# A change to a kernel

A Trainium2 kernel in Tile for eight cores. Each change is traced through the code before it is run; then its result is given, and at the end why.

## The inputs

From the reference program:

~~~python
kernel_name = 'mk_macaron_d1_jaxref_r4_5c4b86'
~~~

The reference program's inputs, by name, type and shape, before any split over the cores:

~~~text
L0_attn_x: bfloat16 [2, 2048, 256]
L0_attn_W_dq: bfloat16 [256, 64]
L0_attn_W_uq: bfloat16 [64, 256]
L0_attn_W_dkv: bfloat16 [256, 64]
L0_attn_W_uk: bfloat16 [64, 256]
L0_attn_W_uv: bfloat16 [64, 256]
L0_attn_W_o: bfloat16 [256, 256]
L0_ffn_wqkv: bfloat16 [2, 256, 1536]
L0_ffn_q_scale: bfloat16 [2, 64]
L0_ffn_k_scale: bfloat16 [2, 64]
L0_ffn_wo: bfloat16 [2, 512, 256]
L0_ffn_ln_g: bfloat16 [2, 256]
L0_ffn_ln_b: bfloat16 [2, 256]
L0_ffn_w1: bfloat16 [2, 256, 1364]
L0_ffn_b1: bfloat16 [2, 1364]
L0_ffn_w2: bfloat16 [2, 682, 256]
L0_ffn_b2: bfloat16 [2, 256]
~~~

## The kernel

This version passes the check below.

~~~python
import ml_dtypes
import numpy as np
import concourse.bass as bass
from concourse import mybir
A = mybir.ActivationFunctionType
O = mybir.AluOpType
X = mybir.AxisListType.X
F16 = mybir.dt.float16
F32 = mybir.dt.float32
BF = mybir.dt.bfloat16
GROUP = [list(range(8))]
T = 512
HALO = 128
NEG = -1.0e30
MSC = 64.0
def input_shard_spec():
    return {
        "L0_attn_x": ("core_a", ("core_b", "hbm"), None),
        "L0_attn_W_uq": (None, ("core_a", "core_b", "hbm")),
        "L0_attn_W_uk": (None, ("core_a", "core_b", "hbm")),
        "L0_attn_W_uv": (None, ("core_a", "core_b", "hbm")),
    }
def _tables():
    half = np.arange(32, dtype=np.float64) * 2
    inv = 1.0 / 10000.0 ** (half / 64)
    base = (half + 0.4 * 64) / (1.4 * 64)
    pos = np.arange(-HALO, T, dtype=np.float64)
    ang = pos[None] * inv[:, None]
    sc = base[:, None] ** ((pos[None] - 192) / 64)
    cq, sq = 8.0 * np.cos(ang) * sc, 8.0 * np.sin(ang) * sc
    ck, sk = np.cos(ang) / sc, np.sin(ang) / sc
    rep = lambda t: np.tile(t, (4, 1))
    rope = np.stack([rep(cq), rep(sq), rep(ck), rep(sk)], 1).astype(np.float32)
    eye = np.eye(128)
    kk, qq = np.arange(128)[:, None], np.arange(128)[None]
    tri = np.where(kk <= qq, 0.0, NEG)
    blk = np.kron(np.eye(4), np.ones((32, 32)))
    kbias = np.zeros((128, 1))
    kbias[16::32] = MSC
    mats = np.concatenate([m.astype(np.float64) for m in (eye, eye - 1 / 256, -np.ones((128, 128)) / 256, np.ones((128, 128)) / 256, blk, -eye / MSC, tri.T, tri, kbias)], 1)
    return rope.astype(np.float16), mats.astype(ml_dtypes.bfloat16)
class Net:
    def __init__(self, tc, ins, outs, P, PS):
        self.turns = {}
        self.pre = None
        self.tc, self.nc, self.ins, self.outs, self.P, self.PS = tc, tc.nc, ins, outs, P, PS
    def turn(self, key, n):
        c = self.turns.get(key, 0)
        self.turns[key] = c + 1
        return c % n
    def big(self, dt=F32, shape=None):
        t = f"big{self.turn('big', self.nbig)}"
        return self.PS.tile(shape or [128, 2, 512], dt, name=t, tag=t, bufs=1)
    def one(self, dt=F32, shape=None):
        t = f"one{self.turn('one', self.none)}"
        return self.PS.tile(shape or [128, 512], dt, name=t, tag=t, bufs=1)
    def tmp(self, shape, dt, tag, bufs=2):
        t = f"{tag}_{self.turn(tag, bufs)}"
        return self.P.tile(shape, dt, name=t, tag=t, bufs=1)
    def keep(self, shape, dt, name):
        return self.P.tile(shape, dt, name=name, tag=name, bufs=1)
    def warm(self, out, n):
        for _ in range(n):
            self.nc.tensor.matmul(out, self.eyeb, self.matb[:, 0:out.shape[-1]], start=True, stop=True, skip_group_check=True)
    def after(self, inst, prev, why):
        self.tc.add_manual_dep(inst.ins, prev.ins.name, mybir.DependencyInfo(mybir.DependencyClass.NoSync, mybir.DependencyReason.DATA), reason=why)
    def setup(self):
        nc, ins, keep = self.nc, self.ins, self.keep
        rope, mats = _tables()
        nc.scalar.preload_act_table_set("natural_log_exp_and_others")
        self.slot = (nc.gpsimd.partition_id() + 7) % 8
        xin = keep([128, 4, 256], BF, "xin")
        nc.sync.dma_start(out=xin[:], in_=ins["L0_attn_x"].rearrange("a (p t) d -> p (a t) d", p=128))
        self.xin = xin
        matb = keep([128, 1025], BF, "matb")
        mats_d = nc.inline_tensor(mats)
        nc.scalar.dma_start(out=matb[:], in_=mats_d[:, :])
        self.matb = matb
        mat = lambda i: matb[:, 128 * i:128 * i + 128]
        self.eyeb, self.cen, self.mcen, self.var1, self.blk, self.meye = [mat(i) for i in range(6)]
        self.triq, self.trik = mat(6), mat(7)
        self.tri2 = matb[:, None, 768:1024].rearrange("p a (b c) -> p a b c", b=2).to_broadcast([128, 2, 2, 128])
        self.raw, self.wqkv, self.wqk = [], [], []
        wsrc = [ins["L0_ffn_wqkv"][l].rearrange("(k p) f -> p k f", p=128) for l in range(2)]
        self.raw = [self.tmp([128, 2, 1024], BF, "raw", 2) for l in range(2)]
        self.wqkv = [keep([128, 2, 512], BF, f"wv{l}") for l in range(2)]
        nc.sync.dma_start(out=self.raw[0][:], in_=wsrc[0][:, :, 0:1024])
        rows = keep([48, 128], BF, "rows")
        nc.gpsimd.memset(rows[:], 0.0)
        for n, r in (("L0_ffn_q_scale", 0), ("L0_ffn_k_scale", 4)):
            nc.gpsimd.dma_start(out=rows[r:r + 4, :].rearrange("r (j d) -> r j d", j=4), in_=ins[n].rearrange("l (h d) -> (l h) d", h=2)[:, None, :].to_broadcast([4, 4, 32]))
        for n, r in (("L0_ffn_ln_g", 8), ("L0_ffn_ln_b", 12), ("L0_ffn_b2", 16)):
            nc.gpsimd.dma_start(out=rows[r:r + 4, :], in_=ins[n].rearrange("l (k p) -> (l k) p", p=128))
        b1d = ins["L0_ffn_b1"]
        for l in range(2):
            for g in range(2):
                nc.gpsimd.dma_start(out=rows[20 + 11 * l + 5 * g:25 + 11 * l + 5 * g, :], in_=b1d[l, 682 * g:682 * g + 640].rearrange("(c p) -> c p", p=128))
            nc.gpsimd.dma_start(out=rows[30 + 11 * l:31 + 11 * l, :].rearrange("r (g f) -> r g f", g=2)[:, :, 0:42], in_=b1d[l:l + 1, :].rearrange("l (g f) -> l g f", g=2)[:, :, 640:682])
        ropef = keep([128, 4, HALO + T], F16, "ropef")
        rope_d = nc.inline_tensor(rope)
        nc.scalar.dma_start(out=ropef[:], in_=rope_d[:, :, :])
        self.ropef = ropef
        cst = keep([128, 5], F32, "cst")
        flag_d = nc.inline_tensor(np.ascontiguousarray(np.broadcast_to(np.array([[0, 1], [1, 1], [1, 1], [1, 0], [0, 1], [1, 1], [1, 1], [1, 0]], np.float32)[:, None, :], (8, 128, 2))))
        pid = nc.scalar.partition_id()
        nc.scalar.dma_start(out=cst[:, 3:5], in_=flag_d[bass.ds(pid, 1), :, :].rearrange("a p f -> p (a f)"))
        nc.vector.memset(cst[:, 1:2], 1e-5)
        nc.vector.memset(cst[:, 2:3], 1e-30)
        self.kbias, self.eps, self.tiny, self.flag, self.next = [cst[:, i:i + 1] for i in range(5)]
        nc.scalar.dma_start(out=self.wqkv[0][:], in_=wsrc[0][:, :, 1024:1536])
        self.wo = [keep([128, 4, 256], BF, f"wo{l}") for l in range(2)]
        self.w2 = [keep([128, 6, 256], BF, f"w2{l}") for l in range(2)]
        self.w1, self.b1, self.w1b = [None, None], [None, None], [None, None]
        self.wqk, self.tab, self.tah = [None, None], [None, None], [None, None]
        self.load_ff(0, nc.sync)
        nc.sync.dma_start(out=self.raw[1][:], in_=wsrc[1][:, :, 0:1024])
        nc.scalar.dma_start(out=self.wqkv[1][:], in_=wsrc[1][:, :, 1024:1536])
        eye16 = keep([128, 128], F16, "eye16")
        nc.vector.tensor_copy(eye16[:], self.eyeb)
        self.eye16 = eye16[:]
        nc.vector.tensor_copy(cst[:, 0:1], matb[:, 1024:1025])
        self.x16 = keep([128, 2, 1 + HALO + T], F16, "x16")
        self.xm16 = keep([128, 2, 1 + T], F16, "xm16")
        self.r32 = keep([128, 2, T], F32, "r32")
        self.x32 = keep([128, 2, T], F32, "x32")
        self.QK = [keep([128, 2, 2, HALO + T], F16, f"QK{p}") for p in range(2)]
        self.vA = keep([128, 5, 8, 65], F16, "vA")
        nc.vector.memset(self.vA[:, 1:5, :, 64:65], 1.0)
        nc.vector.tensor_copy(self.vA[:, 0, :, 64:65], self.flag[:, None, :].to_broadcast([128, 8, 1]))
        self.hT = keep([128, 6, T], F16, "hT")
        nc.gpsimd.memset(self.hT[:, 5, :], 0.0)
        self.rls = keep([128, 16, 2, 4], F32, "rls")
        self.onesb = keep([128, 1], BF, "onesb")
        nc.vector.memset(self.onesb[:], 1.0)
        self.load_x()
        self.cols = keep([128, 48], F32, "cols")
        self.colb = keep([128, 48], BF, "colb")
        tp = self.one(BF, [128, 48])
        nc.tensor.transpose(tp[:], rows[:], self.eyeb[0:48, 0:48])
        nc.vector.tensor_copy(self.cols[:], tp[:])
        nc.vector.tensor_copy(self.colb[:], tp[:])
        self.b2 = lambda l, k: self.cols[:, 16 + 2 * l + k:17 + 2 * l + k]
        self.prep_qk(0)
    def prep_qk(self, l):
        nc, keep = self.nc, self.keep
        wp = keep([128, 2, 2, 2, 2, 128], BF, f"wqk{l}")
        for two in range(2):
            nc.vector.tensor_copy(wp[:].rearrange("p k w q t (h d) -> p (k w q) t h d", h=4)[:, :, two, :, :],
                                  self.raw[l][:].rearrange("p k (w h t d) -> p (k w) h t d", w=4, h=4, t=2)[:, :, :, two, :])
        eng = nc.vector
        tab = keep([128, 2, 2, 2, T], F16, f"tab{l}")
        tah = keep([128, 2, 2, HALO], F16, f"tah{l}")
        for t in range(2):
            for h in range(2):
                cq, ck = self.cols[:, 2 * l + h:2 * l + h + 1], self.cols[:, 4 + 2 * l + h:5 + 2 * l + h]
                eng.tensor_scalar(tab[:, t, h, 0, :], self.ropef[:, t, HALO:], cq, None, op0=O.mult)
                eng.tensor_scalar(tab[:, t, h, 1, :], self.ropef[:, 2 + t, HALO:], ck, None, op0=O.mult)
                eng.tensor_scalar(tah[:, t, h, :], self.ropef[:, 2 + t, 0:HALO], ck, None, op0=O.mult)
        self.wqk[l], self.tab[l], self.tah[l] = wp, tab, tah
    def load_ff(self, l, eng):
        nc, ins = self.nc, self.ins
        self.w1b[l] = self.tmp([128, 2, 1364], BF, "w1b", 1)
        eng.dma_start(out=self.w1b[l][:], in_=ins["L0_ffn_w1"][l].rearrange("(k p) f -> p k f", p=128))
        eng.dma_start(out=self.wo[l][:], in_=ins["L0_ffn_wo"][l].rearrange("(k p) f -> p k f", p=128))
        nc.gpsimd.memset(self.w2[l][:, 5, :], 0.0)
        eng.dma_start(out=self.w2[l][:, 0:5, :], in_=ins["L0_ffn_w2"][l, 0:640].rearrange("(k p) f -> p k f", p=128))
        eng.dma_start(out=self.w2[l][0:42, 5, :], in_=ins["L0_ffn_w2"][l, 640:682])
    def prep_ff(self, l):
        nc, keep, w1b = self.nc, self.keep, self.w1b[l]
        w1 = keep([128, 2, 11, 128], F16, f"w1s{l}")
        w1p = keep([128, 2, 128], BF, f"w1p{l}")
        nc.gpsimd.memset(w1p[:], 0.0)
        for g in range(2):
            nc.gpsimd.tensor_copy(w1p[:, :, 64 * g:64 * g + 42], w1b[:, :, 682 * g + 640:682 * g + 682])
        for k in range(2):
            lg = self.cols[:, 8 + 2 * l + k:9 + 2 * l + k]
            nc.vector.tensor_scalar(w1[:, k, 0:10, :].rearrange("p (g c) f -> p g (c f)", g=2), w1b[:, k, :].rearrange("p (g f) -> p g f", g=2)[:, :, 0:640], lg, None, op0=O.mult)
            nc.vector.tensor_scalar(w1[:, k, 10, :], w1p[:, k, :], lg, None, op0=O.mult)
        pb = self.one()
        for c in range(11):
            for k in range(2):
                if c < 10:
                    o = 128 * c if c < 5 else 682 + 128 * (c - 5)
                    lh = w1b[:, k, o:o + 128]
                else:
                    lh = w1p[:, k, :]
                nc.tensor.matmul(pb[:, c:c + 1], lh, self.colb[:, 12 + 2 * l + k:13 + 2 * l + k], start=(k == 0), stop=(k == 1))
        b1 = keep([128, 11], F32, f"b1{l}")
        nc.vector.tensor_tensor(b1[:], pb[:, 0:11], self.cols[:, 20 + 11 * l:31 + 11 * l], op=O.add)
        self.w1[l], self.b1[l] = w1, b1
    def load_mla(self):
        nc, ins, keep = self.nc, self.ins, self.keep
        wd = keep([128, 2, 128], BF, "wd")
        nc.sync.dma_start(out=wd[:, :, 0:64], in_=ins["L0_attn_W_dq"].rearrange("(k p) f -> p k f", p=128))
        nc.sync.dma_start(out=wd[:, :, 64:128], in_=ins["L0_attn_W_dkv"].rearrange("(k p) f -> p k f", p=128))
        wu = keep([128, 2, 64], BF, "wu")
        wuv = keep([128, 2, 32], BF, "wuv")
        nc.gpsimd.memset(wu[:], 0.0)
        nc.gpsimd.memset(wuv[:], 0.0)
        for h in range(2):
            nc.sync.dma_start(out=wu[0:64, h, 32 * h:32 * h + 16], in_=ins["L0_attn_W_uq"][:, 16 * h:16 * h + 16])
        nc.sync.dma_start(out=wu[64:128, 0, :].rearrange("p (h d) -> p h d", h=2)[:, :, 0:16], in_=ins["L0_attn_W_uk"].rearrange("p (h d) -> p h d", h=2))
        nc.sync.dma_start(out=wuv[64:128, :, 0:16], in_=ins["L0_attn_W_uv"].rearrange("p (h d) -> p h d", h=2))
        nc.gpsimd.tensor_scalar(wu[0:64], wu[0:64], 0.25, None, op0=O.mult)
        woA = keep([128, 2, 256], BF, "woA")
        nc.sync.dma_start(out=woA[:], in_=ins["L0_attn_W_o"].rearrange("(k p) f -> p k f", p=128))
        eye32 = keep([128, 128], F32, "eye32")
        nc.gpsimd.tensor_copy(eye32[:], self.eyeb)
        self.wd, self.wu, self.wuv, self.woA, self.eye32 = wd, wu, wuv, woA, eye32[:]
    def norm(self, src, w):
        nc = self.nc
        xc = self.big()[:, :, 0:w]
        for k in range(2):
            nc.tensor.matmul(xc[:, k, :], self.cen, src(k), start=True, stop=False)
            nc.tensor.matmul(xc[:, k, :], self.mcen, src(1 - k), start=False, stop=True)
        sq = self.tmp([128, 2, w], BF, "sq")
        nc.scalar.activation(sq[:], xc, A.Square)
        va = self.one(shape=[128, w])
        self.warm(va[:], 3)
        for k in range(2):
            nc.tensor.matmul(va[:], self.var1, sq[:, k, :], start=(k == 0), stop=(k == 1))
        rs = self.tmp([128, w], F32, "rs", 3)
        ln = nc.scalar.activation(rs[:], va[:], A.Ln, bias=self.eps)
        if self.pre is not None:
            self.after(ln, self.pre, "table set ahead of the norm")
        last = nc.scalar.activation(rs[:], rs[:], A.Exp, scale=-0.5)
        return xc, rs, last
    def normed(self, src, out, w):
        xc, rs, last = self.norm(src, w)
        self.nc.vector.tensor_tensor(out, xc, rs[:, None, :].to_broadcast([128, 2, w]), op=O.mult)
        return last
    def halo_exchange(self):
        nc, tc = self.nc, self.tc
        send = self.tmp([128, 2, 129], F16, "hsend")
        nc.vector.tensor_scalar(send[:], self.r32[:, :, T - 129:T], self.next, None, op0=O.mult)
        ev = self.tmp([128, 8, 2, 129], F16, "hev", 1)
        with tc.collective(replica_groups=GROUP, shared_outs=[ev[:]], sems=1) as cc:
            (recv,) = cc.sems
            cc.remote_dma_broadcast_einops(ev[:], send[:], remote_sem=recv, repeat="R p k f -> S p R k f")
            cc.wait_inc(recv, 16, acquire=[ev[:]])
        self.recv = nc.gpsimd.tensor_copy(self.x16[:, :, 0:129], ev[:, bass.ds(self.slot, 1), :, :].rearrange("p a k f -> p (a k) f"))
    def col_exchange(self):
        nc, tc = self.nc, self.tc
        send = self.tmp([128, 2], F16, "csend")
        nc.vector.tensor_scalar(send[:], self.r32[:, 1, T - 1:T].to_broadcast([128, 2]), self.next, None, op0=O.mult)
        ev = self.tmp([128, 8, 2], F16, "cev")
        with tc.collective(replica_groups=GROUP, shared_outs=[ev[:]], sems=1) as cc:
            (recv,) = cc.sems
            cc.remote_dma_broadcast_einops(ev[:], send[:], remote_sem=recv, repeat="R p f -> S p R f")
            cc.wait_inc(recv, 16, acquire=[ev[:]])
        nc.gpsimd.tensor_copy(self.xm16[:, 1, 0:1], ev[:, bass.ds(self.slot, 1), 0:1].rearrange("p a f -> p (a f)"))
    def rope(self, ps, w, cos, sin, dst):
        nc = self.nc
        raw = self.tmp([128, 2, w], F16, "rawqk", 3)
        nc.scalar.activation(raw[:], ps, A.Copy, scale=0.0625)
        sq = self.tmp([128, 2, w], BF, "sq")
        nc.vector.tensor_tensor(sq[:], raw[:], raw[:], op=O.mult)
        ss = self.one(shape=[128, w])
        self.warm(ss[:], 2)
        for h in range(2):
            nc.tensor.matmul(ss[:], self.blk, sq[:, h, :], start=(h == 0), stop=(h == 1))
        m1 = self.tmp([128, 2, w], F16, "m1", 1)
        m2 = self.tmp([128, 2, w], F16, "m2", 1)
        rot = self.tmp([128, 2, w], F16, "qn", 3)
        v = lambda t: t[:].rearrange("p h (g n) -> p h g n", g=2)
        nc.vector.tensor_tensor(v(m1), v(raw), cos, op=O.mult)
        nc.vector.tensor_tensor(v(m2), v(raw), sin, op=O.mult)
        nc.vector.tensor_tensor(rot[:, 0, :], m1[:, 0, :], m2[:, 1, :], op=O.subtract)
        nc.vector.tensor_tensor(rot[:, 1, :], m1[:, 1, :], m2[:, 0, :], op=O.add)
        rn = self.tmp([128, w], F32, "rs", 3)
        ln = nc.scalar.activation(rn[:], ss[:], A.Ln, bias=self.tiny)
        if self.pre is not None:
            self.after(ln, self.pre, "table set ahead of the norm")
        nc.scalar.activation(rn[:], rn[:], A.Exp, scale=-0.5)
        nc.vector.tensor_scalar(rn[:], rn[:], 16e12, None, op0=O.min)
        dst(v(rot), rn[:].rearrange("p (g n) -> p g n", g=2))
    def qk_w(self, l, which, p, half, k):
        return self.wqk[l][:, k, which, p, half, :]
    def xcols(self, k, lo, n):
        c = 129 + lo - k
        return self.x16[:, k, c:c + n]
    def proj(self, l, p, hf):
        nc, o = self.nc, 256 * hf
        ps = self.big()
        for h in range(2):
            for qk in range(2):
                for k in range(2):
                    nc.tensor.matmul(ps[:, h, 256 * qk:256 * qk + 256], self.qk_w(l, qk, p, h, k), self.xcols(k, o, 256), start=(k == 0), stop=(k == 1))
        tab = self.tab[l]
        def dst(rot, rn):
            if p == 0 or hf == 1:
                fin = nc.gpsimd.tensor_tensor(self.QK[p][:, :, :, HALO + o:HALO + o + 256], rot, rn[:, None, :, :].to_broadcast([128, 2, 2, 256]), op=O.mult)
                self.after(fin, self.recv, "the halo is needed sooner")
            else:
                for qk, eng in ((1, nc.vector), (0, nc.gpsimd)):
                    eng.tensor_tensor(self.QK[p][:, :, qk, HALO + o:HALO + o + 256], rot[:, :, qk], rn[:, qk:qk + 1, :].to_broadcast([128, 2, 256]), op=O.mult)
        self.rope(ps[:], 512, tab[:, 0, :, :, o:o + 256], tab[:, 1, :, :, o:o + 256], dst)
    def proj_halo(self, l):
        nc = self.nc
        ps = self.one(shape=[128, 2, 256])
        for h in range(2):
            for p in range(2):
                for k in range(2):
                    nc.tensor.matmul(ps[:, h, 128 * p:128 * p + 128], self.qk_w(l, 1, p, h, k), self.xcols(k, -HALO, HALO), start=(k == 0), stop=(k == 1))
        tah = self.tah[l]
        def dst(rot, rn):
            for p in range(2):
                nc.vector.tensor_tensor(self.QK[p][:, :, 1, 0:HALO], rot[:, :, p, :], rn[:, p:p + 1, :].to_broadcast([128, 2, HALO]), op=O.mult)
        bc = lambda t: tah[:, t, :, None, :].to_broadcast([128, 2, 2, HALO])
        self.rope(ps[:], 256, bc(0), bc(1), dst)
    def layer(self, l):
        nc = self.nc
        self.oT = self.tmp([128, 4, T], F16, "oT", 1)
        self.pr = {}
        self.proj(l, 0, 0)
        self.vproj(l, 2)
        self.proj(l, 1, 0)
        self.vproj(l, 1)
        self.proj_halo(l)
        self.scores(1, 0, 0, 8)
        self.scores(1, 0, 1)
        self.vproj(l, 0)
        self.scores(1, 1, 0, 4)
        self.scores(1, 1, 1)
        self.scores(0, 0, 0)
        self.mix(1, 0)
        self.scores(0, 0, 1)
        self.mix(1, 1)
        self.scores(0, 1, 0)
        self.scores(0, 1, 1)
        self.mix(0, 1)
        self.wo_part(l, 254, T)
        self.col_exchange()
        if self.w1[l] is None:
            self.prep_ff(l)
        if self.wqk[1] is None:
            self.prep_qk(1)
        self.mix(0, 0)
        tail, head = (255, T), (0, 255)
        h16, last = self.shifted(*tail)
        self.wo_part(l, 0, 254)
        self.feed(l, *tail, h16, last)
        h16, last = self.shifted(*head)
        self.feed_out(l, *tail)
        if l == 0:
            self.halo_exchange()
        self.feed(l, *head, h16, last)
        if l == 0:
            self.vproj(1, 4)
            self.proj(1, 0, 1)
        self.feed_out(l, *head)
        if l == 0:
            self.vproj(1, 3)
            self.proj(1, 1, 1)
        if l == 0 and self.w1[1] is None:
            self.load_ff(1, nc.sync)
            self.load_mla()
    def shifted(self, a, b):
        h16 = self.tmp([128, 2, b - a], F16, "h16")
        return h16, self.normed(lambda k: self.xm16[:, k, 1 - k + a:1 - k + b], h16[:], b - a)
    def wo_part(self, l, a, b):
        nc, n = self.nc, b - a
        wo = (self.big() if n > 256 else self.one(shape=[128, 2, 256]))[:, :, 0:n]
        for m in (1, 0):
            for k in range(4):
                nc.tensor.matmul(wo[:, m, :], self.wo[l][:, k, 128 * m:128 * m + 128], self.oT[:, k, a:b], start=(k == 0), stop=(k == 3))
        nc.vector.tensor_tensor(self.r32[:, :, a:b], wo, self.r32[:, :, a:b], op=O.add)
        nc.scalar.activation(self.xm16[:, :, 1 + a:1 + b], self.r32[:, :, a:b], A.Copy)
    def feed(self, l, a, b, h16, prev):
        nc, sl, b1, n = self.nc, slice(a, b), self.b1[l], b - a
        mm = lambda c, out: [nc.tensor.matmul(out, self.w1[l][:, k, c, :], h16[:, k, :], start=(k == 0), stop=(k == 1)) for k in range(2)]
        gelus = []
        for c in (10, 0, 1, 2, 3, 4):
            gg = self.tmp([128, 257], F16, "gg", 3)[:, 0:n]
            if c == 10:
                pa = self.one()[:, 0:n]
                self.warm(pa, 4)
                mm(10, pa)
                g = nc.scalar.activation(gg[0:42, :], pa[64:106, :], A.Gelu, bias=b1[64:106, 10:11])
                nc.vector.scalar_tensor_tensor(self.hT[0:42, 5, sl], pa[0:42, :], b1[0:42, 10:11], gg[0:42, :], op0=O.add, op1=O.mult)
            else:
                if c % 2:
                    pg, pa = self.one()[:, 0:n], self.one()[:, 0:n]
                else:
                    ps = self.big()[:, :, 0:n]
                    pg, pa = ps[:, 1, :], ps[:, 0, :]
                mm(5 + c, pg)
                mm(c, pa)
                g = nc.scalar.activation(gg, pg, A.Gelu, bias=b1[:, 5 + c:6 + c])
                nc.vector.scalar_tensor_tensor(self.hT[:, c, sl], pa, b1[:, c:c + 1], gg, op0=O.add, op1=O.mult)
            self.after(g, prev, "gelu after the other table set")
            gelus.append(g)
        pre = nc.scalar.preload_act_table_set("natural_log_exp_and_others")
        for g in gelus:
            self.after(pre, g, "table set after the last gelu")
        self.pre = pre
    def feed_out(self, l, a, b):
        nc, sl, n = self.nc, slice(a, b), b - a
        y = self.big()[:, :, 0:n]
        self.warm(y[:, 0, :], 2)
        for m in range(2):
            for k in range(6):
                nc.tensor.matmul(y[:, m, :], self.w2[l][:, k, 128 * m:128 * m + 128], self.hT[:, k, sl], start=(k == 0), stop=(k == 5))
            nc.vector.scalar_tensor_tensor(self.r32[:, m, sl], y[:, m, :], self.b2(l, m), self.r32[:, m, sl], op0=O.add, op1=O.add)
            if l == 0:
                nc.scalar.activation(self.own16()[:, m, sl], self.r32[:, m, sl], A.Copy)
        if l == 1:
            nc.vector.scalar_tensor_tensor(self.x32[:, :, sl], self.r32[:, :, sl], 0.5, self.x32[:, :, sl], op0=O.mult, op1=O.add)
    def vproj(self, l, t):
        nc = self.nc
        ps = self.one()
        for k in range(2):
            nc.tensor.matmul(ps[:], self.xcols(k, 128 * (t - 1), 128), self.wqkv[l][:, k, :], start=(k == 0), stop=(k == 1))
        nc.scalar.activation(self.vA[:, t, :, 0:64], ps[:].rearrange("p (h d) -> p h d", h=8), A.Copy)
    def scores(self, hf, p, jj, warm=0):
        nc, i0 = self.nc, 2 * hf
        s = self.big()
        if warm:
            self.warm(self.one()[:], warm)
        for j in range(2):
            nc.tensor.matmul(s[:, j, :].rearrange("p (a b c) -> p a b c", a=2, b=2), self.eyeb, self.tri2, start=True, stop=True, skip_group_check=True)
        for kt, i, c, n in ((i0, i0, 0, 128), (i0 + 1, i0, 128, 256), (i0 + 2, i0 + 1, 384, 128)):
            for h in range(2):
                for j in range(2):
                    r = slice(64 * jj + 32 * j, 64 * jj + 32 * j + 32)
                    nc.tensor.matmul(s[:, j, c:c + n], self.QK[p][r, h, 1, 128 * kt:128 * kt + 128],
                                     self.QK[p][r, h, 0, HALO + 128 * i:HALO + 128 * i + n], start=False, stop=True, skip_group_check=True)
        if self.safe:
            for j in range(2):
                for qi in range(2):
                    self.subtract_max(s, j, qi, slice(64 * jj + 32 * j, 64 * jj + 32 * j + 32), i0 + qi, p)
        pr = self.tmp([128, 4, 2, 128], BF, "probs", 7)
        nc.scalar.activation(pr[:].rearrange("p a b c -> p (a b c)"), s[:].rearrange("p a b -> p (a b)"), A.Exp)
        self.pr[hf, 2 * p + jj] = pr
    def subtract_max(self, s, j, qi, r, i, p):
        nc, QK = self.nc, self.QK[p]
        sq = self.one(shape=[128, 256])
        for kt in range(2):
            nc.tensor.matmul(sq[:, 128 * kt:128 * kt + 128], self.eyeb, self.triq if kt else self.trik, start=True, stop=True, skip_group_check=True)
        for h in range(2):
            nc.tensor.matmul(sq[:], QK[r, h, 0, HALO + 128 * i:HALO + 128 * i + 128], QK[r, h, 1, 128 * i:128 * i + 256], start=False, stop=True, skip_group_check=True)
        m = self.tmp([128, 1], F32, "lmax", 2)
        nc.vector.tensor_reduce(m[:], sq[:], axis=X, op=O.max)
        neg = self.tmp([128, 128], BF, "lneg", 2)
        nc.vector.tensor_scalar(neg[:], m[:].to_broadcast([128, 128]), -1.0, None, op0=O.mult)
        for kt in range(2):
            c = 256 * qi + 128 * kt
            nc.tensor.matmul(s[:, j, c:c + 128], neg[:], self.eyeb, start=False, stop=True, skip_group_check=True)
    def mix(self, hf, qi):
        nc, i = self.nc, 2 * hf + qi
        tp, ots = None, []
        for g in range(2):
            o = self.one()
            for h in range(4):
                pr = self.pr[hf, 2 * g + h // 2]
                for kt in range(2):
                    nc.tensor.matmul(o[:, 65 * h:65 * h + 65], pr[:, 2 * (h % 2) + qi, kt, :], self.vA[:, i + kt, 4 * g + h, :], start=(kt == 0), stop=(kt == 1))
            og = o[:, 0:260].rearrange("p (h d) -> p h d", h=4)
            rl = self.rls[:, self.nmix, g]
            nc.vector.reciprocal(rl, og[:, :, 64])
            ot = self.tmp([128, 4, 64], F16, "o16", 4)
            nc.vector.tensor_tensor(ot[:], og[:, :, 0:64], rl[:, :, None].to_broadcast([128, 4, 64]), op=O.mult)
            ots.append(ot)
        self.nmix += 1
        tp = self.one(F16, [128, 4, 128])
        for k in range(4):
            nc.tensor.transpose(tp[:, k, :], ots[k // 2][:].rearrange("p h d -> p (h d)")[:, 128 * (k % 2):128 * (k % 2) + 128], self.eye16)
        nc.vector.tensor_copy(self.oT[:, :, 128 * i:128 * i + 128], tp[:])
    def own16(self):
        return self.x16[:, :, 129:129 + T]
    def ffn(self):
        nc = self.nc
        t16 = self.tmp([128, 2, T], F16, "QT0", 1)
        nc.scalar.activation(t16[:], self.x32[:], A.Copy)
        for a, b in ((255, T), (0, 255)):
            sl, n = slice(a, b), b - a
            xc, rs, _ = self.norm(lambda k: t16[:, k, sl], n)
            nc.vector.tensor_tensor(self.r32[:, :, sl], xc, rs[:, None, :].to_broadcast([128, 2, n]), op=O.mult)
            nc.scalar.activation(self.own16()[:, :, sl], self.r32[:, :, sl], A.Copy)
            if b == T:
                self.halo_exchange()
        for p in range(2):
            self.vproj(0, 4 - p)
            self.proj(0, p, 1)
        for l in range(2):
            self.layer(l)
    def mla(self):
        nc, tc = self.nc, self.tc
        wide = self.tmp([128, 2, 8, 256], F16, "wide", 1)
        call = [wide[:, 0], wide[:, 1]]
        for hf in (1, 0):
            sl = slice(256 * hf, 256 * hf + 256)
            x1 = self.tmp([128, 2, 256], F16, "t16", 2)
            nc.scalar.activation(x1[:], self.x32[:, :, sl], A.Copy)
            y = self.tmp([128, 2, 256], F16, "h16")
            self.normed(lambda k: x1[:, k, :], y[:], 256)
            cp = self.one(shape=[128, 256])
            for k in range(2):
                nc.tensor.matmul(cp[:], self.wd[:, k, :], y[:, k, :], start=(k == 0), stop=(k == 1))
            c16 = self.tmp([128, 256], F16, "c16")
            nc.scalar.activation(c16[:], cp[:], A.Copy)
            with tc.collective(replica_groups=GROUP, shared_outs=[call[hf]], sems=1) as cc:
                (recv,) = cc.sems
                cc.remote_dma_broadcast_einops(call[hf], c16[:], remote_sem=recv, repeat="R p f -> S p R f")
                cc.wait_inc(recv, 16, acquire=[call[hf]])
        self.QT = QT = [self.tmp([128, 2048], F16, "QT0", 1), self.tmp([128, 2048], F16, "oT", 1)]
        self.KT = KT = self.keep([128, 2048], F16, "KT")
        self.VT = VT = self.keep([128, 2, 16, 64], BF, "VT")
        wuv = self.wuv[:].rearrange("p h d -> p (h d)")
        for hf in (1, 0):
            for qb in range(4):
                sl = slice(512 * qb + 256 * hf, 512 * qb + 256 * hf + 256)
                qs = self.big()
                for b in range(2):
                    src = call[hf][:, 4 * b + qb, :]
                    nc.tensor.matmul(qs[64 * b:64 * b + 64, 1, 0:256], self.wu[64:128, 0, :], src[64:128], start=True, stop=True, skip_group_check=True)
                    for h in range(2):
                        nc.tensor.matmul(qs[64 * b:64 * b + 64, 0, 256 * h:256 * h + 256], self.wu[0:64, h, :], src[0:64], start=True, stop=True, skip_group_check=True)
                nc.scalar.activation(KT[:, sl], qs[:, 1, 0:256], A.Identity, bias=self.kbias)
                nc.vector.tensor_copy(QT[0][:, sl], qs[:, 0, 0:256])
                nc.scalar.activation(QT[1][:, sl], qs[:, 0, 256:512], A.Copy)
            for b in range(2):
                pv = self.one()
                for n in range(8):
                    nc.tensor.matmul(pv[:, 64 * n:64 * n + 64], call[hf][64:128, 4 * b + n // 2, 128 * (n % 2):128 * (n % 2) + 128], wuv[64:128, :], start=True, stop=True, skip_group_check=True)
                nc.vector.tensor_copy(VT[:, b].rearrange("p (q h t) d -> p h q t d", q=4, h=2)[:, hf], pv[:].rearrange("p (q t d) -> p q t d", q=4, t=2))
        nc.gpsimd.memset(VT[:].rearrange("p b t (h d) -> p (b t h) d", h=2)[:, :, 16:17], 1.0)
        self.mp = [self.keep([128, 2, 4, 32], BF, f"mp{i}") for i in range(4)]
        for t in self.mp:
            nc.gpsimd.memset(t[:], 0.0)
        self.osend = osend = self.keep([128, 8, 4, 32], F16, "osend")
        work = []
        order = [1, 3, 5, 7, 6, 4, 2, 0]
        self.accd = self.PS.tile([128, 512], F32, name="acc", tag="acc", bufs=1)
        self.p1 = None
        for t in range(9):
            p1 = self.mla_max(order[t], t) if t < 8 else []
            p2 = self.mla_out(order[t - 1]) if t else []
            n = max(len(p1), len(p2))
            for i in range(n):
                for lst in (p2, p1):
                    for f in lst[len(lst) * i // n:len(lst) * (i + 1) // n]:
                        f()
        orecv = self.tmp([128, 4, 256], F16, "m1", 1)
        od = self.tmp([128, 8, 4, 32], F16, "m2", 1)
        with tc.collective(replica_groups=GROUP, shared_outs=[od[:]], sems=1) as cc:
            (recv,) = cc.sems
            cc.remote_dma_broadcast_einops(od[:], osend[:], remote_sem=recv, rearrange="R p S t d -> S p R t d")
            cc.wait_inc(recv, 16, acquire=[od[:]])
        nc.vector.tensor_copy(orecv[:].rearrange("p t (r d) -> p r t d", r=8), od[:])
        oT = self.tmp([128, 2, T], F16, "QT0", 1)
        for k in range(2):
            tp = self.one(F16, [128, 512])
            for t in range(4):
                nc.tensor.transpose(tp[:, 128 * t:128 * t + 128], orecv[:, t, 128 * k:128 * k + 128], self.eye16)
            nc.scalar.activation(oT[:, k, :], tp[:], A.Copy)
        ps = self.big()
        for m in range(2):
            for k in range(2):
                nc.tensor.matmul(ps[:, m, :], self.woA[:, k, 128 * m:128 * m + 128], oT[:, k, :], start=(k == 0), stop=(k == 1))
        nc.vector.tensor_tensor(self.x32[:], ps[:], self.x32[:], op=O.add)
    def mla_max(self, qb, turn):
        nc, QT, KT = self.nc, self.QT, self.KT
        steps = []
        for i in (2 * qb, 2 * qb + 1):
            nkb = i // 4 + 1
            mx = self.tmp([128, 4, 4], F32, "mx", 3)
            mp = self.mp[2 * (turn % 2) + i % 2]
            def scores(kb, g2, i=i, nkb=nkb, mx=mx):
                w = 512 if kb < nkb - 1 else 128 * (i % 4 + 1)
                s = [self.one(), self.one()]
                for j in range(2):
                    r = slice(64 * j, 64 * j + 64)
                    self.p1 = nc.tensor.matmul(s[j][:, 0:w], QT[g2][r, 128 * i:128 * i + 128], KT[r, 512 * kb:512 * kb + w], start=True, stop=True, skip_group_check=True)
                if kb == nkb - 1:
                    for j in range(2):
                        self.p1 = nc.tensor.matmul(s[j][:, w - 128:w], self.eyeb, self.triq, start=False, stop=True, skip_group_check=True)
                for _ in range(4 if turn == 0 else 1):
                    d = nc.tensor.matmul(self.accd[:, 256:512], self.eyeb, self.matb[:, 0:256], start=False, stop=True, skip_group_check=True)
                    self.after(d, self.p1, "keeps the PE clock up")
                for j in range(2):
                    nc.vector.tensor_reduce(mx[:, 2 * g2 + j, kb:kb + 1], s[j][:, 0:w], axis=X, op=O.max)
            def fold(nkb=nkb, mx=mx, mp=mp):
                for h in range(2):
                    nc.vector.tensor_reduce(mp[:, h, h::2, 16:17], mx[:, 2 * h:2 * h + 2, 0:nkb], axis=X, op=O.max)
            steps += [lambda kb=kb, g2=g2, f=scores: f(kb, g2) for kb in range(nkb) for g2 in range(2)]
            steps.append(fold)
        def augment():
            q = slice(256 * qb, 256 * qb + 256)
            for h in range(2):
                qa = self.one(shape=[128, 256])
                nc.tensor.matmul(qa[:], self.eye16, QT[h][:, q], start=True, stop=True, skip_group_check=True)
                for t in range(2):
                    nc.tensor.matmul(qa[:, 128 * t:128 * t + 128], self.mp[2 * (turn % 2) + t][:, h].rearrange("p a b -> p (a b)"), self.meye, start=False, stop=True, skip_group_check=True)
                nc.scalar.activation(QT[h][:, q], qa[:], A.Copy)
        steps.append(augment)
        return steps
    def mla_out(self, qb):
        nc, QT, KT, VT = self.nc, self.QT, self.KT, self.VT
        last = qb
        state = {}
        def probs(m, g2):
            s = self.big()
            w = 512 if m < last else 384
            for kk in range(2):
                kt = 2 * m + kk
                lo = 0 if m < last or kk == 0 else 128
                for j in range(2):
                    r = slice(64 * j, 64 * j + 64)
                    mm = nc.tensor.matmul(s[:, j, 256 * kk:256 * kk + 256 - lo], KT[r, 128 * kt:128 * kt + 128], QT[g2][r, 256 * qb + lo:256 * qb + 256], start=True, stop=True, skip_group_check=True)
                    self.after(mm, self.p1, "not ahead of the maxima")
                if m == last:
                    for j in range(2):
                        nc.tensor.matmul(s[:, j, 256 * kk:256 * kk + 128], self.eyeb, self.trik, start=False, stop=True, skip_group_check=True)
            pr = self.tmp([128, 2, 512], BF, "probs", 7)
            nc.scalar.activation(pr[:, :, 0:w], s[:, :, 0:w], A.Exp)
            state[m, g2] = pr
        def values(m, g2):
            ov = self.accd[:, 0:256]
            pr = state[m, g2]
            for kk in range(2):
                kt = 2 * m + kk
                lo = 0 if m < last or kk == 0 else 128
                for j in range(2):
                    g = 2 * j + g2
                    nc.tensor.matmul(ov[32 * g:32 * g + 32, lo:256], VT[:, j, kt, 32 * g2:32 * g2 + 32], pr[:, j, 256 * kk:256 * kk + 256 - lo], start=(kt == 0), stop=True, skip_group_check=True)
        def finish():
            of = self.tmp([128, 256], F32, "of", 1)
            nc.scalar.activation(of[:], self.accd[:, 0:256], A.Copy)
            tp = self.one(shape=[128, 2, 4, 32])
            for t in range(2):
                nc.tensor.transpose(tp[:, t, :, :].rearrange("p g d -> p (g d)"), of[:, 128 * t:128 * t + 128], self.eye32)
            rl = self.tmp([128, 2, 4], F32, "rl2")
            nc.vector.reciprocal(rl[:], tp[:, :, :, 16])
            qb2, t0 = qb // 2, 2 * (qb % 2)
            for b in range(2):
                dst = self.osend[:, 4 * b + qb2, t0:t0 + 2, :].rearrange("p t (h d) -> p t h d", h=2)
                nc.vector.tensor_tensor(dst, tp[:, :, 2 * b:2 * b + 2, 0:16], rl[:, :, 2 * b:2 * b + 2, None].to_broadcast([128, 2, 2, 16]), op=O.mult)
        units = [(m, g2) for m in range(last + 1) for g2 in range(2)]
        steps = []
        for n in range(0, len(units), 2):
            steps += [lambda u=u: probs(*u) for u in units[n:n + 2]]
            if n:
                steps.append(lambda us=units[n - 2:n]: [values(*u) for u in us])
        steps.append(lambda: [values(*u) for u in units[-2:]])
        steps.append(finish)
        return steps
    def finish(self):
        nc, tc = self.nc, self.tc
        zt = self.tmp([128, 1026], BF, "zt", 1)
        z = self.tmp([128, 2, T], BF, "m2", 1)
        nc.scalar.activation(z[:], self.x32[:], A.Copy)
        if not self.safe:
            lim = self.tmp([128, 4], F32, "lim", 1)
            allr = self.rls[:].rearrange("p n a b -> p (n a b)")
            nc.vector.tensor_reduce(lim[:, 0:1], allr, axis=X, op=O.max)
            nc.vector.tensor_reduce(lim[:, 1:2], allr, axis=X, op=O.min)
            nc.vector.tensor_scalar(lim[:, 2:3], lim[:, 0:1], 2.0 ** 64, None, op0=O.is_gt)
            nc.vector.tensor_scalar(lim[:, 3:4], lim[:, 1:2], 2.0 ** -100, None, op0=O.is_lt)
            nc.vector.tensor_copy(zt[:, 1024:1026], lim[:, 2:4])
        else:
            nc.vector.memset(zt[:, 1024:1026], 0.0)
        for t in range(4):
            tp = self.one(BF, [128, 256])
            for k in range(2):
                nc.tensor.transpose(tp[:, 128 * k:128 * k + 128], z[:, k, t::4], self.eyeb)
            nc.vector.tensor_copy(zt[:, 256 * t:256 * t + 256], tp[:])
        every = self.tmp([128, 8, 1026], BF, "wide", 1)
        with tc.collective(replica_groups=GROUP, shared_outs=[every[:]], sems=1) as cc:
            (recv,) = cc.sems
            cc.remote_dma_broadcast_einops(every[:], zt[:], remote_sem=recv, repeat="R p f -> S p R f")
            cc.wait_inc(recv, 16, acquire=[every[:]])
        nc.sync.dma_start(out=self.outs[0].rearrange("a (s p t) d -> p (a s) (t d)", p=128, t=4), in_=every[:, :, 0:1024])
        if not self.safe:
            bad = self.tmp([128, 1], BF, "bad", 1)
            nc.vector.tensor_reduce(bad[:], every[:, :, 1024:1026], axis=mybir.AxisListType.XY, op=O.max)
            tot = self.one(shape=[128, 1])
            nc.tensor.matmul(tot[0:1, :], bad[:], self.onesb[:, 0:1], start=True, stop=True)
            self.verdict = self.tmp([1, 1], mybir.dt.int32, "verdict", 1)
            nc.vector.tensor_copy(self.verdict[:], tot[0:1, :])
    def load_x(self):
        nc = self.nc
        tp = self.big(BF, [128, 2, 512])
        for t in range(4):
            for k in range(2):
                nc.tensor.transpose(tp[:, k, 128 * t:128 * t + 128], self.xin[:, t, 128 * k:128 * k + 128], self.eyeb)
        nc.vector.tensor_copy(self.x32[:].rearrange("p k (n t) -> p k t n", t=4), tp[:].rearrange("p k (t n) -> p k t n", t=4))
def kernel(tc, ins, outs):
    with tc.sbuf_pool(name="sb", bufs=1) as P:
        n = Net(tc, ins, outs, P, None)
        def stage(name, nbig, none, *fs):
            with tc.psum_pool(name=name, bufs=1) as PS:
                n.PS, n.nbig, n.none = PS, nbig, none
                for f in fs:
                    f()
        def again():
            n.safe, n.nmix = True, 0
            stage("ps3", 2, 4, n.load_x, n.ffn)
            stage("ps4", 2, 3, n.mla)
            stage("ps5", 2, 4, n.ffn, n.finish)
        n.safe, n.nmix = False, 0
        stage("ps0", 2, 4, n.setup, n.ffn)
        stage("ps1", 2, 3, n.mla)
        stage("ps2", 2, 4, n.ffn, n.finish)
        unsafe = tc.nc.values_load(n.verdict[:], min_val=0, max_val=128)
        with tc.If(unsafe > 0):
            again()
~~~

## The check

Each version is built for the chip and then run in the instruction-level simulator with its race detector on. The run must end, and the outputs must be finite and agree with the reference within bounds. A version can fail by a data race, a semaphore race, a deadlock, NaN or inf, wrong values, a read of memory that it has not written, or a refusal by the build. The simulator fills memory that was never written with NaN and refuses most reads of bytes that still belong to an earlier tile. Tile gives a tile its slot at its first write; tiles of one tag take their slots in the order in which the code first writes them, while other ready work may be reordered; a deadlock over slots is found when the kernel is built.

## Change 1, to the kernel above

~~~diff
--- before.py
+++ after.py
@@ -468,17 +468,18 @@
         nc.vector.tensor_copy(self.oT[:, :, 128 * i:128 * i + 128], tp[:])
     def own16(self):
         return self.x16[:, :, 129:129 + T]
-    def ffn(self):
-        nc = self.nc
-        t16 = self.tmp([128, 2, T], F16, "QT0", 1)
-        nc.scalar.activation(t16[:], self.x32[:], A.Copy)
-        for a, b in ((255, T), (0, 255)):
-            sl, n = slice(a, b), b - a
-            xc, rs, _ = self.norm(lambda k: t16[:, k, sl], n)
-            nc.vector.tensor_tensor(self.r32[:, :, sl], xc, rs[:, None, :].to_broadcast([128, 2, n]), op=O.mult)
-            nc.scalar.activation(self.own16()[:, :, sl], self.r32[:, :, sl], A.Copy)
-            if b == T:
-                self.halo_exchange()
+    def ffn_norm(self, hf):
+        nc, sl = self.nc, slice(256 * hf, 256 * hf + 256)
+        t16 = self.tmp([128, 2, 256], F16, "t16", 2)
+        nc.scalar.activation(t16[:], self.x32[:, :, sl], A.Copy)
+        xc, rs, _ = self.norm(lambda k: t16[:, k, :], 256)
+        nc.vector.tensor_tensor(self.r32[:, :, sl], xc, rs[:, None, :].to_broadcast([128, 2, 256]), op=O.mult)
+        nc.scalar.activation(self.own16()[:, :, sl], self.r32[:, :, sl], A.Copy)
+        if hf == 1:
+            self.halo_exchange()
+    def ffn(self, halves=(0,)):
+        for hf in halves:
+            self.ffn_norm(hf)
         for p in range(2):
             self.vproj(0, 4 - p)
             self.proj(0, p, 1)
@@ -507,58 +508,85 @@
         self.KT = KT = self.keep([128, 2048], F16, "KT")
         self.VT = VT = self.keep([128, 2, 16, 64], BF, "VT")
         wuv = self.wuv[:].rearrange("p h d -> p (h d)")
-        for hf in (1, 0):
-            for qb in range(4):
-                sl = slice(512 * qb + 256 * hf, 512 * qb + 256 * hf + 256)
-                qs = self.big()
-                for b in range(2):
-                    src = call[hf][:, 4 * b + qb, :]
-                    nc.tensor.matmul(qs[64 * b:64 * b + 64, 1, 0:256], self.wu[64:128, 0, :], src[64:128], start=True, stop=True, skip_group_check=True)
-                    for h in range(2):
-                        nc.tensor.matmul(qs[64 * b:64 * b + 64, 0, 256 * h:256 * h + 256], self.wu[0:64, h, :], src[0:64], start=True, stop=True, skip_group_check=True)
-                nc.scalar.activation(KT[:, sl], qs[:, 1, 0:256], A.Identity, bias=self.kbias)
-                nc.vector.tensor_copy(QT[0][:, sl], qs[:, 0, 0:256])
-                nc.scalar.activation(QT[1][:, sl], qs[:, 0, 256:512], A.Copy)
+        def qk_round(qb, hf):
+            sl = slice(512 * qb + 256 * hf, 512 * qb + 256 * hf + 256)
+            qs = self.big()
             for b in range(2):
-                pv = self.one()
-                for n in range(8):
-                    nc.tensor.matmul(pv[:, 64 * n:64 * n + 64], call[hf][64:128, 4 * b + n // 2, 128 * (n % 2):128 * (n % 2) + 128], wuv[64:128, :], start=True, stop=True, skip_group_check=True)
-                nc.vector.tensor_copy(VT[:, b].rearrange("p (q h t) d -> p h q t d", q=4, h=2)[:, hf], pv[:].rearrange("p (q t d) -> p q t d", q=4, t=2))
-        nc.gpsimd.memset(VT[:].rearrange("p b t (h d) -> p (b t h) d", h=2)[:, :, 16:17], 1.0)
+                src = call[hf][:, 4 * b + qb, :]
+                nc.tensor.matmul(qs[64 * b:64 * b + 64, 1, 0:256], self.wu[64:128, 0, :], src[64:128], start=True, stop=True, skip_group_check=True)
+                for h in range(2):
+                    nc.tensor.matmul(qs[64 * b:64 * b + 64, 0, 256 * h:256 * h + 256], self.wu[0:64, h, :], src[0:64], start=True, stop=True, skip_group_check=True)
+            nc.scalar.activation(KT[:, sl], qs[:, 1, 0:256], A.Identity, bias=self.kbias)
+            nc.vector.tensor_copy(QT[0][:, sl], qs[:, 0, 0:256])
+            nc.scalar.activation(QT[1][:, sl], qs[:, 0, 256:512], A.Copy)
+        def v_round(hf, b):
+            pv = self.one()
+            for n in range(8):
+                nc.tensor.matmul(pv[:, 64 * n:64 * n + 64], call[hf][64:128, 4 * b + n // 2, 128 * (n % 2):128 * (n % 2) + 128], wuv[64:128, :], start=True, stop=True, skip_group_check=True)
+            nc.scalar.activation(VT[:, b].rearrange("p (q h t) d -> p h q t d", q=4, h=2)[:, hf], pv[:].rearrange("p (q t d) -> p q t d", q=4, t=2), A.Copy)
         self.mp = [self.keep([128, 2, 4, 32], BF, f"mp{i}") for i in range(4)]
         for t in self.mp:
             nc.gpsimd.memset(t[:], 0.0)
-        self.osend = osend = self.keep([128, 8, 4, 32], F16, "osend")
-        work = []
-        order = [1, 3, 5, 7, 6, 4, 2, 0]
+        self.osend = osend = self.keep([128, 2, 8, 2, 32], F16, "osend")
+        od = self.tmp([128, 2, 8, 2, 32], F16, "m2", 1)
         self.accd = self.PS.tile([128, 512], F32, name="acc", tag="acc", bufs=1)
         self.p1 = None
+        def exchange(hf):
+            with tc.collective(replica_groups=GROUP, shared_outs=[od[:, hf]], sems=1) as cc:
+                (recv,) = cc.sems
+                cc.remote_dma_broadcast_einops(od[:, hf], osend[:, hf], remote_sem=recv, rearrange="R p S t d -> S p R t d")
+                cc.wait_inc(recv, 16, acquire=[od[:, hf]])
+        def project(hf):
+            sl = slice(256 * hf, 256 * hf + 256)
+            orecv = self.tmp([128, 2, 256], F16, "m1", 1)
+            nc.vector.tensor_copy(orecv[:].rearrange("p t (r d) -> p r t d", r=8), od[:, hf])
+            tp = self.one(F16, [128, 2, 256])
+            for k in range(2):
+                for t in range(2):
+                    nc.tensor.transpose(tp[:, k, 128 * t:128 * t + 128], orecv[:, t, 128 * k:128 * k + 128], self.eye16)
+            oT = self.tmp([128, 2, 256], F16, "t16", 2)
+            nc.scalar.activation(oT[:], tp[:], A.Copy)
+            ps = self.one(shape=[128, 2, 256])
+            for m in range(2):
+                for k in range(2):
+                    nc.tensor.matmul(ps[:, m, :], self.woA[:, k, 128 * m:128 * m + 128], oT[:, k, :], start=(k == 0), stop=(k == 1))
+            nc.vector.tensor_tensor(self.x32[:, :, sl], ps[:], self.x32[:, :, sl], op=O.add)
+        def weave(*lists):
+            n = max(len(x) for x in lists)
+            for i in range(n):
+                for x in lists:
+                    for f in x[len(x) * i // n:len(x) * (i + 1) // n]:
+                        f()
+        order = [1, 3, 5, 7, 6, 4, 2, 0]
+        qk_round(0, 1)
+        qk_round(0, 0)
+        qk_round(1, 1)
+        qk_round(1, 0)
+        rest = [lambda hf=hf, b=b: v_round(hf, b) for hf in (1, 0) for b in range(2)] + [lambda qb=qb, hf=hf: qk_round(qb, hf) for qb in (2, 3) for hf in (1, 0)]
+        aug, fin = {}, {}
         for t in range(9):
-            p1 = self.mla_max(order[t], t) if t < 8 else []
-            p2 = self.mla_out(order[t - 1]) if t else []
-            n = max(len(p1), len(p2))
-            for i in range(n):
-                for lst in (p2, p1):
-                    for f in lst[len(lst) * i // n:len(lst) * (i + 1) // n]:
-                        f()
-        orecv = self.tmp([128, 4, 256], F16, "m1", 1)
-        od = self.tmp([128, 8, 4, 32], F16, "m2", 1)
-        with tc.collective(replica_groups=GROUP, shared_outs=[od[:]], sems=1) as cc:
-            (recv,) = cc.sems
-            cc.remote_dma_broadcast_einops(od[:], osend[:], remote_sem=recv, rearrange="R p S t d -> S p R t d")
-            cc.wait_inc(recv, 16, acquire=[od[:]])
-        nc.vector.tensor_copy(orecv[:].rearrange("p t (r d) -> p r t d", r=8), od[:])
-        oT = self.tmp([128, 2, T], F16, "QT0", 1)
-        for k in range(2):
-            tp = self.one(F16, [128, 512])
-            for t in range(4):
-                nc.tensor.transpose(tp[:, 128 * t:128 * t + 128], orecv[:, t, 128 * k:128 * k + 128], self.eye16)
-            nc.scalar.activation(oT[:, k, :], tp[:], A.Copy)
-        ps = self.big()
-        for m in range(2):
-            for k in range(2):
-                nc.tensor.matmul(ps[:, m, :], self.woA[:, k, 128 * m:128 * m + 128], oT[:, k, :], start=(k == 0), stop=(k == 1))
-        nc.vector.tensor_tensor(self.x32[:], ps[:], self.x32[:], op=O.add)
+            p1, p2 = [], rest
+            if t < 8:
+                p1, aug[t] = self.mla_max(order[t], t)
+            if t:
+                for f in p1[:2]:
+                    f()
+                p1 = p1[2:]
+                aug[t - 1]()
+                if t > 1:
+                    fin[t - 2]()
+                p2, fin[t - 1] = self.mla_out(order[t - 1])
+            if t == 6:
+                exchange(1)
+            weave(p2, p1)
+            if t == 0:
+                nc.gpsimd.memset(VT[:].rearrange("p b t (h d) -> p (b t h) d", h=2)[:, :, 16:17], 1.0)
+            if t == 6:
+                project(1)
+                self.ffn_norm(1)
+        fin[7]()
+        exchange(0)
+        project(0)
     def mla_max(self, qb, turn):
         nc, QT, KT = self.nc, self.QT, self.KT
         steps = []
@@ -593,8 +621,7 @@
                 for t in range(2):
                     nc.tensor.matmul(qa[:, 128 * t:128 * t + 128], self.mp[2 * (turn % 2) + t][:, h].rearrange("p a b -> p (a b)"), self.meye, start=False, stop=True, skip_group_check=True)
                 nc.scalar.activation(QT[h][:, q], qa[:], A.Copy)
-        steps.append(augment)
-        return steps
+        return steps, augment
     def mla_out(self, qb):
         nc, QT, KT, VT = self.nc, self.QT, self.KT, self.VT
         last = qb
@@ -632,9 +659,8 @@
                 nc.tensor.transpose(tp[:, t, :, :].rearrange("p g d -> p (g d)"), of[:, 128 * t:128 * t + 128], self.eye32)
             rl = self.tmp([128, 2, 4], F32, "rl2")
             nc.vector.reciprocal(rl[:], tp[:, :, :, 16])
-            qb2, t0 = qb // 2, 2 * (qb % 2)
             for b in range(2):
-                dst = self.osend[:, 4 * b + qb2, t0:t0 + 2, :].rearrange("p t (h d) -> p t h d", h=2)
+                dst = self.osend[:, qb % 2, 4 * b + qb // 2, :, :].rearrange("p t (h d) -> p t h d", h=2)
                 nc.vector.tensor_tensor(dst, tp[:, :, 2 * b:2 * b + 2, 0:16], rl[:, :, 2 * b:2 * b + 2, None].to_broadcast([128, 2, 2, 16]), op=O.mult)
         units = [(m, g2) for m in range(last + 1) for g2 in range(2)]
         steps = []
@@ -643,8 +669,7 @@
             if n:
                 steps.append(lambda us=units[n - 2:n]: [values(*u) for u in us])
         steps.append(lambda: [values(*u) for u in units[-2:]])
-        steps.append(finish)
-        return steps
+        return steps, finish
     def finish(self):
         nc, tc = self.nc, self.tc
         zt = self.tmp([128, 1026], BF, "zt", 1)
@@ -695,11 +720,11 @@
                     f()
         def again():
             n.safe, n.nmix = True, 0
-            stage("ps3", 2, 4, n.load_x, n.ffn)
+            stage("ps3", 2, 4, n.load_x, lambda: n.ffn((1, 0)))
             stage("ps4", 2, 3, n.mla)
             stage("ps5", 2, 4, n.ffn, n.finish)
         n.safe, n.nmix = False, 0
-        stage("ps0", 2, 4, n.setup, n.ffn)
+        stage("ps0", 2, 4, n.setup, lambda: n.ffn((1, 0)))
         stage("ps1", 2, 3, n.mla)
         stage("ps2", 2, 4, n.ffn, n.finish)
         unsafe = tc.nc.values_load(n.verdict[:], min_val=0, max_val=128)
~~~

### Trace

1. Hunks in order.
 - `ffn` is split: `ffn_norm(hf)` handles columns 256*hf to 256*hf+256 through tag `t16` (2 slots), with the halo exchange at hf=1. `ffn(halves=(0,))` follows.
 - In `mla`, the KT/QT/VT production becomes `qk_round` and `v_round`, and the VT copy moves from Vector to Scalar.
 - `osend` and `od` become [128,2,8,2,32] F16, and `od` is created early in tag `m2_0`.
 - `exchange(hf)`, `project(hf)` and `weave` are new, and the turn loop is rewritten.
 - `mla_max` returns `steps, augment`; `mla_out` returns `steps, finish`; the osend index changes.
 - Stages ps0 and ps3 call `n.ffn((1, 0))`; ps2 and ps5 keep `n.ffn`.

2. Does each normalised half exist before use? In ps0, halves 1 and 0 are both written. `halo_exchange` reads `self.r32[:, :, T - 129:T]`, columns 383 to 511, all inside half 1 (256 to 511). In ps2 only half 0 runs, so half 1 must come from `mla`. At t == 6, `self.ffn_norm(1)` writes r32 and x16 for 256..511 after `project(1)`. `proj(0,p,1)` for k=1 starts at c = 129+256-1 = 384, which is own column 255, in half 0. That half is written by `ffn_norm(0)` before proj. Both halves are covered.

3. Is anything in x16 or r32 still needed when t=6 overwrites it? `mla` reads only x32, wd, wu, wuv and woA. The previous ffn's r32 readers end in `feed_out`, traced earlier. x32 half 1 is read by x1 at the start and updated by `project(1)` before the norm. `self.recv` is set again here, before the `self.after(fin, self.recv, ...)` of ps2. No forward edge arises.

4. Are KT and QT present in turn 0? order[0]=1, so i = 2,3 and nkb=1. For i=3, w=512 reads KT 0..511 and QT 384..511. `qk_round(0,1)` and `(0,0)` write 256..511 and 0..255. Turn 1 is qb=3: i=6,7 and KT 0..1023, written by rounds 0 and 1. Rounds 2 and 3 are in `rest`, eight steps fully consumed by the turn 0 weave. Turn 2 (qb=5, KT up to 1535) comes later. All writers precede readers.

5. Is VT complete before `values`? The four `v_round` steps are in turn 0's weave, and the memset of columns 16 and 48 follows it. The first `values` is in turn 1. Had the memset come first, `v_round` would have erased the ones; it comes after. `v_round` on Scalar reads fp32 PSUM and writes BF in SBUF through a partition dim plus q,t,d, which Scalar can do. The lambdas bind hf, b and qb as defaults.

6. Augment ordering. At t=1, two scores of qb=3 run, then `aug[0]()` rewrites QT columns 256..511. Those scores used i=6, columns 768..895, untouched. `aug[0]` needs the folds of turn 0, all run in the turn 0 weave. It reads mp[0], mp[1]; turn 1 folds write mp[2], mp[3]; turn 2 folds write mp[0], mp[1] only after `aug[0]`. The probs of qb=1 follow `aug[0]`. For t=8, p1 is empty and `p1[:2]` is harmless; `aug[7]()` runs before the probs of qb=0. `mla_max` makes two mx tiles per turn out of three slots, and each fold drains in its own turn.

7. Could the accumulator be overwritten before it is read? `values` restarts accd[:,0:256] at kt == 0. Turn 1 runs values for qb=1; turn 2 calls `fin[0]()` before weaving qb=3. Turn 6 calls `fin[4]`; turn 8 calls `fin[6]`; `fin[7]()` comes after the loop. Every finish precedes the next restart. Dummy matmuls in accd[:,256:512] have start=False, so they clear no bits and touch other columns. The same-bank Scalar read in `finish` and the dummies lie in one tile, where the bank tracker serialises the two engines. The Trainium skill's PSUM page makes such an overlap a collision error, so the ordering is needed, and it is present.

8. Is osend filled before `exchange(1)`? Odd qb are order[0..3], finished by fin[0..3] in turns 2 to 5. At t=6, `fin[4]` (qb=6) writes osend[:,0], then `exchange(1)` sends osend[:,1] with all of qb=1,3,5,7. Slots are 4*b + qb//2: 0..3 and 4..7, all eight. Even qb are fin[4..7], and `exchange(0)` follows `fin[7]()`. Later writes to osend[:,0] are disjoint from the DMA's bytes.

9. Layout at the receiver. Formerly t0 = 2*(qb%2) placed the half in t; now qb%2 is the leading index. `project(hf)` writes x32 columns 256*hf+128*t+p, the same token. orecv is [t,(r d)] with r*32+d, as before.

10. Slots. od is 2*8*2*32*2 = 2048 bytes, equal to the rope m2 tile. Its first write is `exchange(1)`, and no other m2 tile is written before `exchange(0)` and its read. orecv in m1 is 1024 bytes, used twice in sequence. `t16` tiles are [128,2,256] everywhere, 1024 bytes. QT[0] alone holds QT0 during `mla`, so moving oT to `t16` matters: QT0 is still live at t=6, and `project(1)` does not use it. QT[1] in oT is likewise untouched.

11. PSUM in ps1: two bigs take 4 banks, three ones take 3, acc takes 1: 8. The project tp is 1024 bytes and ps 2048, one bank each. In ps, group m=0 is finished before m=1's start clears bits, and data stays. norm uses one big and one `one`, each drained before its reuse in code order. The probs ring of 7 holds at most four live tiles. No slot cycle shows.

12. Collectives. od[:,1] and od[:,0] are disjoint, each with its own semaphore, wait of 16 and acquire. The halo's hev slot has one earlier reader, the copy to x16 in the previous ffn, tracked by the tile. All cores run the same order: exchange(1), halo, exchange(0). No stray increment can satisfy another wait from these lines.

13. Weighing. The riskiest new access is the t=6 block, sending and projecting half 1 while qb 4, 2 and 0 remain. `fin[3]` at turn 5 and the oT in `t16` close it. Next is the delayed finish, closed by `fin[t-2]()` ahead of the next weave. No fault is left standing; a pass is forecast, the remaining doubt being the collectives' internals.

Verdict before the run: it passes the check (chance of passing: 85 in 100).

### Result

The version passed the check.

## Why change 1 passed

A near version produced NaN or inf:

~~~text
concourse.bass_interp.WorkerFailure: Worker process crashed during simulation: 1 (exit code 1), 2 (exit code 1), 3 (exit code 1), 4 (exit code 1), 5 (exit code 1), 6 (exit code 1), 7 (exit code 1), 8 (exit code 1)
Worker 1 raised bass_rust.NonfiniteError: rl2_0_2083 has 8192 nonfinite elements, 100%
(The other workers' errors are in this exception's `raised`, and on stderr.)
~~~

From that version to this one:

~~~diff
--- before.py
+++ after.py
@@ -577,9 +577,9 @@
                     fin[t - 2]()
                 p2, fin[t - 1] = self.mla_out(order[t - 1])
-            else:
-                nc.gpsimd.memset(VT[:].rearrange("p b t (h d) -> p (b t h) d", h=2)[:, :, 16:17], 1.0)
             if t == 6:
                 exchange(1)
             weave(p2, p1)
+            if t == 0:
+                nc.gpsimd.memset(VT[:].rearrange("p b t (h d) -> p (b t h) d", h=2)[:, :, 16:17], 1.0)
             if t == 6:
                 project(1)
~~~

The easiest place to break was the ones column of `VT`. `v_round` copies whole 64-column rows into `VT`, and `wuv` is zeroed except `wuv[64:128, :, 0:16]`, so every copy leaves zeros in columns 16 and 48. `finish` divides by exactly those columns: `nc.vector.reciprocal(rl[:], tp[:, :, :, 16])`.

The change moves the four `v_round` steps into `rest`, which runs in turn 0's `weave(p2, p1)`. The passing version writes the `memset` of 1.0 under `if t == 0:` after that weave. Tile keeps code order between overlapping writes, so the ones land last and before turn 1's first `values`.

The near version had the same `memset` in an `else:` before `weave`, and the later copies erased it. Each softmax sum became 0 and its reciprocal inf. The message fits: `rl2_0_2083` is 100% nonfinite. One `rl2` tile has 128*2*4 = 1024 elements, and 8192 is 8 times that; the message does not say what the factor stands for.

In the old kernel both `v` loops stood before the `memset`. The deciding rule, that the last write in code order prevails, comes from the code under Tile's dependency tracking; the message confirms it.

On a chip. No chip run of this version is shown, and a pass in the simulator leaves that open.

The trace in hindsight. The forecast was right. Step 5 decided it: it named the ones, the erasing `v_round` and the memset after the weave, exactly what the near version shows. Step 13 ranked the t=6 block as riskiest instead.

Step 12 is false: "The halo's hev slot has one earlier reader". In ps0 `halo_exchange` runs twice, once in `ffn_norm(1)` and once in `layer` for `l == 0`, so two copies into `x16` precede the one in ps1. Step 3 is false: "`mla` reads only x32, wd, wu, wuv and woA"; it also reads `eyeb`, `triq`, `trik`, `meye`, `eye16`, `eye32` and `kbias`.

The pass settles, for the simulator, the collective doubts of steps 12 and 13.

To carry over. When producers are deferred into an interleaved list, check that any small constant patched into their output, such as a ones column used as a softmax denominator, is still written after the last full-width producer and before the first reader.
